# A change to a kernel

A Trainium2 kernel in raw Bass. Each change is traced through the code before it is run; then its result is given, and at the end why.

## The inputs

The reference program's inputs, by name, type and shape:

~~~text
x: float32 [32, 128, 128]
ctx_1024: float32 [32, 128, 128]
L0_xattn_Wi_w: float32 [8, 384]
L0_xattn_Wi_b: float32 [8]
L0_xattn_Wf_w: float32 [8, 384]
L0_xattn_Wf_b: float32 [8]
L0_xattn_gn_w: float32 [128]
L0_xattn_gn_b: float32 [128]
L0_ffn_gate_w: float32 [128, 8]
L0_ffn_w1: float32 [8, 128, 512]
L0_ffn_w2: float32 [8, 512, 128]
L1_xattn_w_q: float32 [128, 1024]
L1_xattn_w_k: float32 [128, 1024]
L1_xattn_w_v: float32 [128, 1024]
L1_xattn_w_o: float32 [1024, 128]
L1_ffn_Win: float32 [128, 64]
L1_ffn_bin_: float32 [64]
L1_ffn_W1: float32 [64, 16]
L1_ffn_b1: float32 [64, 16]
L1_ffn_W2: float32 [64, 16]
L1_ffn_b2: float32 [64]
L1_ffn_Wout: float32 [64, 128]
L1_ffn_bout: float32 [128]
~~~

## The kernel

This version passes the check below. Parts that the changes do not touch are left out, as marked.

~~~python
from contextlib import ExitStack
import concourse.bass as bass
from concourse import mybir
F32 = mybir.dt.float32
F32R = mybir.dt.float32r
BF16 = mybir.dt.bfloat16
U32 = mybir.dt.uint32
ALU = mybir.AluOpType
ACT = mybir.ActivationFunctionType
AX = mybir.AxisListType.X
P = 128
G = 4
T = G * P
H0, D0 = 8, 16
E0, F0 = 8, 512
FC = F0 // P
NU = E0 * FC
H1, D1 = 16, 64
HQ = 4
NK = (H1 // HQ) * G
# ... lines 21 to 28 stand in the diff
    def __init__(self, base, off=0):
        self.base, self.off = base, off
    def count(self, per, n):
# ... lines 32 to 38 left out
        self.sem, self.per = sem, per
    def at(self, g, n=None):
        v = g.count(self.per, self.per if n is None else n)
        return max(v, 0) if isinstance(v, int) else v
# ... lines 43 to 53 left out
def build(nc, x, ctx_in, Wi_w, Wi_b, Wf_w, Wf_b, gn_w, gn_b, gate_w, w1, w2, w_q, w_k, w_v, w_o,
# ... lines 55 to 59 left out
    with ExitStack() as es:
        def sb(name, shape, dt=F32):
            return es.enter_context(nc.sbuf_tensor(name, shape, dt))
# ... lines 63 to 74 stand in the diff
        sel = sb("sel", [ROW2 * 2, 8, P], F32R)
        headmask = sb("headmask", [P, H0])
        expert_no = sb("expert_no", [P, G, E0])
# ... lines 78 to 88 left out
        w1h, w1l = sb("w1h", [P, E0, F0], F32R), sb("w1l", [P, E0, F0], F32R)
        w2h, w2l = sb("w2h", [P, NU, P], F32R), sb("w2l", [P, NU, P], F32R)
        wqk_h, wqk_l = sb("wqk_h", [P, H1, P], F32R), sb("wqk_l", [P, H1, P], F32R)
        wvo_h, wvo_l = sb("wvo_h", [P, H1, P], F32R), sb("wvo_l", [P, H1, P], F32R)
        f_in = sb("f_in", [P, MI * P])
# ... lines 94 to 98 left out
        xhT, cT = sb("xhT", [P, G, P]), sb("cT", [P, G, P])
# ... lines 100 to 103 left out
        mhl = sb("mhl", [ROW2 * 2, G, P], F32R)
        acol, emd = sb("acol", [P, G, H0]), sb("emd", [P, G, H0])
        work = sb("work", [P, 5632])
        qm = work[:, 0:2048].rearrange("p (n h i) -> p n h i", n=2, h=H0)
        ex = work[:, 2048:3072].rearrange("p (n h i) -> p n h i", n=2, h=4)
        pr = work[:, 3072:4608].rearrange("p (n h i) -> p n h i", n=3, h=HQ)
# ... lines 110 to 119 left out
        x2h, x2l = sb("x2h", [P, T], F32R), sb("x2l", [P, T], F32R)
# ... lines 121 to 130 left out
        uh = sb("uh", [P, HQ, T], F32R)
        ul = sb("ul", [P, HQ, T], F32R)
        cA = sb("cA", [P, G, P])
        cTh, cTl = sb("cTh", [P, G, P], F32R), sb("cTl", [P, G, P], F32R)
# ... lines 135 to 137 left out
        pm = sb("pm", [P, 3, 3, HQ])
        xh4T = work[:, 3072:3584]
        fh = work[:, 4608:5632].rearrange("p (n t) -> p n t", n=2)
# ... lines 141 to 169 left out
        d_done, e_added, e_exp = sig("d_done", 2 * G), sig("e_added", 2 * G), sig("e_exp", 2 * G)
        s_done, c_done, h_done = sig("s_done", 2 * G), sig("c_done", 2 * G), sig("h_done", 2 * G)
# ... lines 172 to 181 left out
        up_done, hh_ready, hl_ready = sig("up_done", NU), sig("hh_ready", NU), sig("hl_ready", NU)
        down_done, ymul = sig("down_done", NU), sig("ymul", E0)
        yadd, y_turned, x2_ready = sig("yadd", E0 - 1), sig("y_turned", 1), sig("x2_ready", 1)
        ca_turned, cth_ready, ctl_ready = sig("ca_turned", 1), sig("cth_ready", 1), sig("ctl_ready", 1)
        xh3_ready, xh3_turned = sig("xh3_ready", 1), sig("xh3_turned", 1)
        x3h_ready, x3l_ready = sig("x3h_ready", 1), sig("x3l_ready", 1)
        u_done, uh_ready, ul_ready = sig("u_done", H1), sig("uh_ready", H1), sig("ul_ready", H1)
        v_done, v_ready = sig("v_done", NK), sig("v_ready", NK)
        a_done, a_max, p_sub, p_exp = sig("a_done", NK), sig("a_max", NK), sig("p_sub", NK), sig("p_exp", NK)
# ... lines 191 to 194 left out
        fu_done, fh_ready, fd_done = sig("fu_done", MI), sig("fh_ready", MI), sig("fd_done", MI)
# ... lines 196 to 280 left out
        def _(pool):
# ... lines 282 to 333 left out
            def head_rstd(g, part):
                if part == 0:
                    pool.wait_ge(ln_var[4].sem, ln_var[4].at(g))
                    gp.tensor_tensor(rstd[4][:], sm[:, 5, :], eps_col[:], ALU.add).then_inc(pool_ln[4].sem, 1)
                    pool.wait_ge(pool_ln[4].sem, pool_ln[4].at(g))
                r = rstd[4][:, 8 * part:8 * part + 8]
                gp.tensor_tensor(r, r, neg_half[:, 0:8], ALU.pow).then_inc(ln_rstd[4].sem, 1)
            hb = hn[:].rearrange("p (b h) d -> p b (h d)", b=G)
            row = lambda t: t[:, :].unsqueeze(1).to_broadcast([P, G, P])
# ... lines 343 to 358 left out
            def experts(g, more):
                n = g.shift(1)
                if more:
# ... lines 362 to 364 left out
                if more:
                    masked_queries(n, 1)
                for e in range(2, E0):
                    expert_sum(g, e)
                    if more and e in (3, 4):
                        masked_queries(n, e - 1)
            def attention(g, more):
                n = g.shift(1)
                rsqrt(2, g, mv[2][:, :, 1])
                for k in range(NK):
                    pool.wait_ge(r_ready.sem, r_ready.at(g, k + 1))
                    gp.tensor_tensor(pr[:, k % 3], pr[:, k % 3],
# ... lines 377 to 390 stand in the diff
                pool.wait_ge(stored.sem, stored.at(g.shift(-1)))
                gp.tensor_tensor(x3b[:], x3[:], f_last[:, :].unsqueeze(1).to_broadcast([P, G, P]),
                                 ALU.add).then_inc(x3b_ready.sem, 1)
            def body(g, more, prev):
                experts(g, more)
                attention(g, more)
            def prologue():
# ... lines 398 to 401 left out
                for part in range(4):
                    head_rstd(g, part)
# ... lines 404 to 408 left out
        def _(act):
            sc = nc.scalar
            act.preload_act_table_set("natural_log_exp_and_others")
            def setup():
                act.wait_ge(set_pe, 1)
                sc.activation(wgx[:], TB[:, 0:64], ACT.Copy)
                sc.activation(wgc[:], TB[:, 64:128], ACT.Copy).then_inc(set_act, 1)
                n_pe, n_act = 1, 1
                for w in range(3):
                    for half in range(2):
# ... lines 419 to 421 left out
                        sc.activation(dst, UP[half][:, :], ACT.Copy).then_inc(set_act, 1)
# ... lines 423 to 426 left out
                    for q in range(4):
# ... lines 428 to 430 left out
                        sc.activation(dst, YB[q % 2][:, :].rearrange("p (i d) -> p i d", i=4),
                                      ACT.Copy, scale=scale).then_inc(set_act, 1)
                for e in range(2 * E0):
                    act.wait_ge(stage_in[e % 2], 16 * (e // 2 + 1))
                    hi = w1h[:, e // 2, :] if e % 2 == 0 else w2h[:, FC * (e // 2):FC * (e // 2) + FC, :].rearrange("p c d -> p (c d)")
                    sc.activation(hi, stage[:, e % 2, :], ACT.Copy).then_inc(stage_hi, 1)
            flat = lambda t: t[:].rearrange("p b d -> p (b d)")
            def queries(g):
                act.wait_ge(xh1_turned.sem, xh1_turned.at(g))
                act.wait_ge(s_done.sem, s_done.at(g.shift(-1)))
                sc.activation(flat(xhT), TB[:, :], ACT.Copy).then_inc(xhT_ready.sem, 1)
            def contexts(g):
                act.wait_ge(c_turned.sem, c_turned.at(g))
                act.wait_ge(h_done.sem, h_done.at(g.shift(-1)))
                sc.activation(flat(cT), TB[:, :], ACT.Copy).then_inc(cT_ready.sem, 1)
                sc.activation(caug[:, :, :, 0:D0], c0[:, :, :].rearrange("p b (h d) -> p b h d", h=H0),
                              ACT.Copy).then_inc(caug_ready.sem, 1)
            def gates(g):
# ... lines 449 to 452 left out
                sc.activation(irow[:], TB[0:H0, :], ACT.Identity, bias=gbias[0:H0, :]).then_inc(gates_read.sem, 1)
            def softplus(g):
                act.wait_ge(act_gates.sem, act_gates.at(g, 1))
                sc.activation(trow[:], frow[:], ACT.Abs).then_inc(act_gates.sem, 1)
                act.wait_ge(act_gates.sem, act_gates.at(g, 2))
                sc.activation(trow[:], trow[:], ACT.Exp, scale=-1.0).then_inc(act_gates.sem, 1)
                act.wait_ge(act_gates.sem, act_gates.at(g, 3))
                sc.activation(trow[:], trow[:], ACT.Ln, bias=1.0).then_inc(softplus_ready.sem, 1)
            def columns(g):
                act.wait_ge(acat_turned.sem, acat_turned.at(g))
                act.wait_ge(x1_ready.sem, x1_ready.at(g.shift(-1)))
                tb = TB[:, :].rearrange("p (b r) -> p b r", b=G)
                sc.activation(acol[:], tb[:, :, 0:H0], ACT.Copy)
                sc.activation(emd[:], tb[:, :, ROW2:ROW2 + H0], ACT.Exp, scale=-1.0).then_inc(acol_ready.sem, 1)
            def decayed(g, k):
                act.wait_ge(e_added.sem, e_added.at(g, k + 1))
                sc.activation(ex[:, k % 2], ex[:, k % 2], ACT.Exp).then_inc(e_exp.sem, 1)
            def head_outputs(g, b):
                act.wait_ge(h_done.sem, h_done.at(g, 2 * b + 2))
                sc.activation(hs[:, H0 * b:H0 * b + H0, :].rearrange("p h d -> p (h d)"),
                              HB[:, 0:H0 * (D0 + 1)], ACT.Copy).then_inc(hs_ready.sem, 1)
            def tokens2(g):
                act.wait_ge(xh2_turned.sem, xh2_turned.at(g))
                sc.activation(flat(xh2T), TB[:, :], ACT.Copy).then_inc(xh2T_ready.sem, 1)
            def logits(g):
                act.wait_ge(logits_done.sem, logits_done.at(g))
                sc.activation(logit[:].rearrange("p b e -> p (b e)"), TB[:, 0:G * E0], ACT.Copy).then_inc(logits_read.sem, 1)
            def top_weight(g):
                act.wait_ge(top_diff.sem, top_diff.at(g))
                sc.activation(pe12[:, 1, :], pe12[:, 0, :], ACT.Exp).then_inc(top_exp.sem, 1)
            def tokens4(g):
                act.wait_ge(xh4_turned.sem, xh4_turned.at(g))
                sc.activation(xh4T, TB[:, :], ACT.Copy).then_inc(xh4T_ready.sem, 1)
            def mlp_inner(g, c):
# ... lines 487 to 493 stand in the diff
                for u in range(NU):
                    e = u // FC
                    if u % FC == 0:
# ... lines 497 to 499 left out
                        else:
                            act.wait_ge(ymul.sem, ymul.at(g.shift(-1)))
                        sc.activation(cb[:, e % 2, :], TB[:, :], ACT.Copy).then_inc(cb_ready.sem, 1)
# ... lines 503 to 509 stand in the diff
                        if MLP_AT <= u < MLP_AT + MI:
                            mlp_inner(p, u - MLP_AT)
                    if more:
                        if u == 6:
                            queries(n)
                        elif u == 7:
                            contexts(n)
                        elif u == 9:
                            gates(n)
                        elif u == 10:
# ... lines 520 to 527 stand in the diff
                        act.wait_ge(ca_turned.sem, ca_turned.at(g))
# ... lines 529 to 538 stand in the diff
                        act.wait_ge(pv_done.sem, pv_done.at(g, k - 1))
                    sc.activation(pts[:, k % 2].rearrange("p h i -> p (h i)"), PTB[k % 2][:, :],
                                  ACT.Copy).then_inc(pts_ready.sem, 1)
                def values(k):
                    act.wait_ge(v_done.sem, v_done.at(g, k + 1))
                    if k >= 2:
# ... lines 545 to 573 stand in the diff
                attention(g, more)
            def prologue():
                setup()
# ... lines 577 to 582 left out
                for k in range(2 * G + 1):
                    if k < 2 * G:
                        decayed(g, k)
                    if k >= 2 and k % 2 == 0:
                        head_outputs(g, k // 2 - 1)
# ... lines 588 to 596 left out
        def _(dve):
# ... lines 598 to 600 left out
            def setup():
                dve.wait_ge(set_pool, 3)
                v.tensor_copy(sel[:], selw)
                v.tensor_copy(ident_bf[:], ident[:]).then_inc(fold_in, 1)
# ... lines 605 to 607 left out
                for w in range(3):
# ... lines 609 to 613 left out
                    for q in range(4):
# ... lines 615 to 617 left out
                        v.scalar_tensor_tensor(view(lo), YB[q % 2][:, :].rearrange("p (i d) -> p i d", i=4), scale,
                                               view(hi), ALU.mult, ALU.subtract).then_inc(set_dve, 1)
                for e in range(2 * E0):
# ... lines 621 to 625 left out
                    v.tensor_tensor(lo, stage[:, e % 2, :], hi, ALU.subtract).then_inc(stage_lo, 1)
                dve.wait_ge(ffn_in, 16 * 25)
                v.tensor_copy(b2_rep, b2_col.to_broadcast([64, P])).then_inc(ffn_fold, 1)
# ... lines 629 to 637 left out
                v.tensor_tensor(f_last[:], TB[:, 0:P], bout_row, ALU.add).then_inc(ffn_fold, 1)
            flat = lambda t: t[:].rearrange("p b d -> p (b d)")
            def moments(i, g, src):
                ch = ln_chain[i]
                ch.begin(g)
                for b in range(G):
                    last = v.bn_stats(stats[:, b, :], src[:, b, :])
                ch.link(last)
                v.memset(spare[:, :], 0.0)
                for b in range(G):
                    last = v.bn_aggr(mv[i][:, b, :], stats[:, b, :])
                last.then_inc(ln_var[i].sem, 1)
            def normalise(i, g, src, dst, ready):
                dve.wait_ge(ln_rstd[i].sem, ln_rstd[i].at(g))
                for b in range(G):
                    last = v.tensor_scalar(dst[:, b, :], src[:, b, :], mv[i][:, b, 0:1],
                                           rstd[i][:, b:b + 1], ALU.subtract, ALU.mult)
                last.then_inc(ready.sem, 1)
# ... lines 656 to 661 left out
            def gate_rows(g, part):
                if part == 0:
# ... lines 664 to 666 left out
                    rows.link(v.scalar_tensor_tensor(trow[:], frow[:], 0.0, trow[:], ALU.min, ALU.subtract))
                    rows.link(v.tensor_tensor_scan(frow[:], keep[:], trow[:], 0.0, ALU.mult, ALU.add))
                elif part == 1:
                    rows.link(v.tensor_tensor(acat[0:H0, :], irow[:], frow[:], ALU.subtract))
                    rows.link(v.tensor_tensor_scan(trow[:], drop[:], acat[0:H0, :], 0.0, ALU.add, ALU.max))
                    v.tensor_tensor(acat[ROW2:ROW2 + H0, :], frow[:], trow[:], ALU.add).then_inc(acat_ready.sem, 1)
                else:
                    dve.wait_ge(d_done.sem, d_done.at(g.shift(-1)))
                    mh = flat(mhl)
                    rows.link(v.tensor_scalar(mh[0:H0, :], trow[:], -1.0, None, ALU.mult))
                    rows.link(v.scalar_tensor_tensor(mh[ROW2:ROW2 + H0, :], trow[:], -1.0, mh[0:H0, :],
                                                     ALU.mult, ALU.subtract))
                    rows.end()
            def decay(g, k):
                b, hf = k // 2, k % 2
                if k == 0:
# ... lines 683 to 695 stand in the diff
                wide = lambda ap: ap.unsqueeze(2).to_broadcast([P, R, D0])
                if part == 0:
                    dve.wait_ge(hs_ready.sem, hs_ready.at(g))
                    gn.begin(g)
                    gn.link(v.scalar_tensor_tensor(sm[:, 0, :], hs[:, :, D0], -1.0, hs[:, :, D0], ALU.mult, ALU.max))
                    gn.link(v.tensor_tensor(sm[:, 0, :], sm[:, 0, :], emd[:].rearrange("p b h -> p (b h)"), ALU.max))
                    gn.link(v.tensor_scalar(sm[:, 1, :], sm[:, 0, :], 1e-6, None, ALU.add))
                    gn.link(v.reciprocal(sm[:, 2, :], sm[:, 1, :]))
                    gn.link(v.tensor_tensor(hn[:], hs[:, :, 0:D0], wide(sm[:, 2, :]), ALU.mult))
                elif part == 1:
                    gn.link(v.reduce_sum(sm[:, 3, :], hn[:], AX))
                    gn.link(v.scalar_tensor_tensor(hn[:], wide(sm[:, 3, :]), -1.0 / D0, hn[:], ALU.mult, ALU.add))
                elif part == 2:
                    gn.link(v.tensor_tensor(hq[:], hn[:], hn[:], ALU.mult))
                    gn.link(v.reduce_sum(sm[:, 4, :], hq[:], AX))
                    v.tensor_scalar(sm[:, 5, :], sm[:, 4, :], 1.0 / D0, None, ALU.mult).then_inc(ln_var[4].sem, 1)
                    gn.end()
                else:
                    dve.wait_ge(ln_rstd[4].sem, ln_rstd[4].at(g))
                    v.tensor_tensor(hn[:], hn[:], wide(rstd[4][:, :]), ALU.mult).then_inc(hn_scaled.sem, 1)
# ... lines 716 to 721 left out
            def split_tokens(g):
                dve.wait_ge(xh2T_ready.sem, xh2T_ready.at(g))
                dve.wait_ge(up_done.sem, up_done.at(g.shift(-1)))
                v.tensor_copy(x2h[:], flat(xh2T)).then_inc(dve_split.sem, 1)
                dve.wait_ge(dve_split.sem, dve_split.at(g))
                v.tensor_tensor(x2l[:], flat(xh2T), x2h[:], ALU.subtract).then_inc(x2hl_ready.sem, 1)
            def choose(g, part):
                wide2 = lambda ap: ap.unsqueeze(2).to_broadcast([P, G, E0])
                if part == 0:
# ... lines 731 to 733 left out
                    for b in range(G):
                        last = v.max(top[:, b, :], logit[:, b, :])
                    tp.link(last)
                    v.memset(spare[:, :], 0.0)
                    v.tensor_tensor(pe12[:, 0, :], top[:, :, 1], top[:, :, 0], ALU.subtract).then_inc(top_diff.sem, 1)
                    for b in range(G):
                        last = v.max_index(topi[:, b, :], top[:, b, :], logit[:, b, :])
# ... lines 741 to 754 left out
            def expert_rows(g):
                dve.wait_ge(comb_turned.sem, comb_turned.at(g))
                dve.wait_ge(cb_done.sem, cb_done.at(g.shift(-1)))
                v.tensor_copy(chl[0:E0, :], TB[0:E0, :]).then_inc(dve_chl.sem, 1)
                dve.wait_ge(dve_chl.sem, dve_chl.at(g))
                v.tensor_tensor(chl[ROW2:ROW2 + E0, :], TB[0:E0, :], chl[0:E0, :],
                                ALU.subtract).then_inc(chl_ready.sem, 1)
# ... lines 762 to 764 left out
            def result(g):
                dve.wait_ge(fd_done.sem, fd_done.at(g))
                dve.wait_ge(x3b_ready.sem, x3b_ready.at(g))
                v.tensor_tensor(flat(res), HB[:, :], flat(x3b), ALU.add).then_inc(res_ready.sem, 1)
            def experts(g, more, prev):
                n, p = g.shift(1), g.shift(-1)
                def scale_out(e):
                    dve.wait_ge(down_done.sem, down_done.at(g, FC * e + FC))
                    dve.wait_ge(cb_ready.sem, cb_ready.at(g, e + 1))
                    if e == 0:
                        dve.wait_ge(y_turned.sem, y_turned.at(g.shift(-1)))
                        dst = flat(yacc)
# ... lines 777 to 780 left out
                            dve.wait_ge(yadd.sem, yadd.at(g.shift(-1)))
                        dst = ytmp[:, e % 2, :]
# ... lines 783 to 791 stand in the diff
                            normalise3(p)
                        elif u == MLP_AT + MI + 1:
                            result(p)
                    if more:
                        if u == 2:
                            moments0(n)
                        elif u == 4:
                            normalise0(n)
                        elif 11 <= u <= 13:
                            gate_rows(n, u - 11)
                        if u - 1 in UNIT_AT:
                            weigh(n, UNIT_AT.index(u - 1))
                        if u in UNIT_AT:
                            decay(n, UNIT_AT.index(u))
                    if u == 30:
                        dve.wait_ge(cth_ready.sem, cth_ready.at(g))
                        v.tensor_tensor(flat(cTl), TB[:, :], flat(cTh), ALU.subtract).then_inc(ctl_ready.sem, 1)
# ... lines 809 to 826 stand in the diff
                    dve.wait_ge(p_exp.sem, p_exp.at(g, k + 1))
# ... lines 828 to 865 stand in the diff
                dve.wait_ge(x3_ready.sem, x3_ready.at(g))
                moments(3, g, x3)
            def body(g, more, prev):
                experts(g, more, prev)
                attention(g, more)
            def prologue():
                setup()
                g = Group(0)
                moments0(g)
                normalise0(g)
                for part in range(3):
                    gate_rows(g, part)
                decay(g, 0)
                for k in range(2 * G):
                    if k + 1 < 2 * G:
                        decay(g, k + 1)
                    weigh(g, k)
                for part in range(4):
                    head_norm(g, part)
                moments1(g)
                normalise1(g)
# ... lines 887 to 895 left out
        def _(pe):
            def split(o, lh, ll, rh, rl, start, stop):
                pe.matmul(o, lh, rh, start=start, stop=False)
                pe.matmul(o, lh, rl, start=False, stop=False)
                return pe.matmul(o, ll, rh, start=False, stop=stop)
            def turn(src, signal):
                for b in range(G):
                    last = pe.transpose(TB[:, P * b:P * b + P], src[:, b, :], ident[:])
                last.then_inc(signal.sem, 1)
            def setup():
                pe.wait_ge(fold_in, 2)
                pe.transpose(TB[:, 0:64], wg[:, 0:P], ident[0:64, 0:64])
                pe.transpose(TB[:, 64:128], wg[:, P:2 * P], ident[0:64, 0:64]).then_inc(set_pe, 1)
                n_act = 1
                for w in range(3):
                    pe.wait_ge(proj_in, 16 * (2 if w < 2 else 4))
                    for half in range(2):
                        if w:
                            pe.wait_ge(set_act, n_act - 1 + half if w == 1 else n_act)
                        for i in range(4):
                            c = 4 * half + i
                            col = 1024 * (w % 2) + P * c
                            last = pe.transpose(UP[half][:, P * i:P * i + P], wqk_s[:, col:col + P], ident[:])
                        last.then_inc(set_pe, 1)
# ... lines 920 to 923 left out
                    for q in range(4):
# ... lines 925 to 928 left out
                        for i in range(4):
# ... lines 930 to 936 left out
                            last = pe.matmul(YB[par][:, P * i:P * i + P], lhs, rhs, start=True, stop=True)
                        last.then_inc(set_pe, 1)
                    n_act += 4
                pe.wait_ge(ffn_fold, 1)
                pe.matmul(TB[:, 0:P], b2_rep, wout_s, start=True, stop=True).then_inc(ffn_pe, 1)
                pe.wait_ge(ffn_fold, 3)
            flat = lambda t: t[:].rearrange("p b d -> p (b d)")
            def gates(g):
                pe.wait_ge(cT_ready.sem, cT_ready.at(g))
                pe.matmul(TB[0:64, :], wgx[:], flat(xhT), start=True, stop=False)
                pe.matmul(TB[0:64, :], wgc[:], flat(cT), start=False, stop=True).then_inc(gates_done.sem, 1)
            def turn_rows(g):
                pe.wait_ge(acat_ready.sem, acat_ready.at(g))
                for b in range(G):
                    last = pe.transpose(TB[:, P * b:P * b + P], acat[:, P * b:P * b + P], ident[:])
# ... lines 952 to 971 stand in the diff
                pe.wait_ge(c_done.sem, c_done.at(g, k + 1))
                pe.wait_ge(caug_ready.sem, caug_ready.at(g))
                if hf == 0:
                    pe.wait_ge(hs_ready.sem, hs_ready.at(g, b))
                for i in range(4):
                    h = 4 * hf + i
                    last = pe.matmul(HB[:, h * (D0 + 1):(h + 1) * (D0 + 1)], ex[:, k % 2, i, :],
                                     caug[:, b, h, :], start=True, stop=True)
                last.then_inc(h_done.sem, 1)
            def logits(g):
                pe.wait_ge(xh2T_ready.sem, xh2T_ready.at(g))
                for b in range(G):
                    last = pe.matmul(TB[:, E0 * b:E0 * b + E0], xh2T[:, b, :], wgate[:], start=True, stop=True)
                last.then_inc(logits_done.sem, 1)
            def turn_choice(g):
                pe.wait_ge(logits_read.sem, logits_read.at(g))
                pe.wait_ge(comb_ready.sem, comb_ready.at(g))
                for b in range(G):
                    last = pe.transpose(TB[0:E0, P * b:P * b + P], comb[:, 2, b, :], ident[:])
                last.then_inc(comb_turned.sem, 1)
# ... lines 992 to 1000 stand in the diff
                for b in range(G):
                    last = pe.matmul(HB[:, P * b:P * b + P], fh[:, c % 2, P * b:P * b + P], f_out[:, c, :],
                                     start=(c == 0 and b == 0), stop=(c == MI - 1), skip_group_check=True)
                last.then_inc(fd_done.sem, 1)
            def experts(g, more, prev):
                n, p = g.shift(1), g.shift(-1)
                pe.wait_ge(x2hl_ready.sem, x2hl_ready.at(g))
                def spread(e):
# ... lines 1009 to 1014 left out
                    if more and e == 2:
                        pe.wait_ge(cT_ready.sem, cT_ready.at(n))
                    elif more and e == 3:
                        pe.wait_ge(gates_read.sem, gates_read.at(n))
                        pe.wait_ge(act_gates.sem, act_gates.at(n, 1))
                    elif more and e == 4:
                        pe.wait_ge(acol_ready.sem, acol_ready.at(n))
                    pe.matmul(TB[:, :], sel[:, e, :], chl[:, :], start=True, stop=True).then_inc(cb_done.sem, 1)
                def up(u):
# ... lines 1024 to 1033 stand in the diff
                    pe.wait_ge(hl_ready.sem, hl_ready.at(g, u + 1))
                    if c == 0 and e >= 2:
# ... lines 1036 to 1046 stand in the diff
                            pe.wait_ge(cb_ready.sem, cb_ready.at(g, 1))
                            turn(xg, xh4_turned)
                        if MLP_AT <= u < MLP_AT + MI:
# ... lines 1050 to 1052 left out
                    if more:
# ... lines 1054 to 1057 left out
                        elif u == 7:
# ... lines 1059 to 1061 left out
                        elif u == 9:
                            pe.wait_ge(cb_ready.sem, cb_ready.at(g, 3))
                            gates(n)
                        elif u == 15:
                            pe.wait_ge(cb_ready.sem, cb_ready.at(g, 4))
                            turn_rows(n)
                        if u in UNIT_AT:
                            k = UNIT_AT.index(u)
                            if k == 0 and prev:
# ... lines 1071 to 1098 stand in the diff
                        pe.wait_ge(x3l_ready.sem, x3l_ready.at(g))
                    if b == 0:
                        pe.wait_ge(ul_ready.sem, ul_ready.at(g, HQ * (q + 1)))
                    if k == 1:
                        pe.wait_ge(ymul.sem, ymul.at(g))
                    if k >= 2:
                        pe.wait_ge(p_sub.sem, p_sub.at(g, k - 1))
                    cols = slice(P * b, P * b + P)
                    split(YB[k % 2][:, :].rearrange("p (h j) -> p h j", h=HQ), x3h[:, b, :], x3l[:, b, :],
                          uh[:, :, cols], ul[:, :, cols], True, True).then_inc(a_done.sem, 1)
                def values(k):
# ... lines 1110 to 1118 stand in the diff
                def turn_probs(k):
                    pe.wait_ge(p_ready.sem, p_ready.at(g, k + 1))
                    if k >= 2:
                        pe.wait_ge(pts_ready.sem, pts_ready.at(g, k - 1))
                    for i in range(HQ):
                        last = pe.transpose(PTB[k % 2][:, P * i:P * i + P], pr[:, k % 3, i, :], ident[:])
                    last.then_inc(pt_done.sem, 1)
                def weighted(k):
                    q, b = k // G, k % G
                    if k == 0 and more:
                        pe.wait_ge(hs_ready.sem, hs_ready.at(n))
                    elif k == 0 and prev:
                        pe.wait_ge(res_ready.sem, res_ready.at(g.shift(-1)))
                    pe.wait_ge(pts_ready.sem, pts_ready.at(g, k + 1))
                    pe.wait_ge(v_ready.sem, v_ready.at(g, k + 1))
                    for i in range(HQ):
                        last = pe.matmul(HB[:, P * b:P * b + P], pts[:, k % 2, i, :], vv[:, k % 2, i, :],
# ... lines 1136 to 1167 stand in the diff
                attention(g, more, prev)
            def prologue():
                setup()
# ... lines 1171 to 1180 left out
                for k in range(2 * G + 1):
                    if k < 2 * G:
                        decay(g, k)
                        scores0(g, k)
                    if k >= 1:
                        outputs(g, k - 1)
# ... lines 1187 to 1219 left out
~~~

## The check

Each version is built for the chip and then run in the instruction-level simulator with its race detector on. The run must end, and the outputs must be finite and agree with the reference within bounds. A version can fail by a data race, a semaphore race, a deadlock, NaN or inf, wrong values, a read of memory that it has not written, or a refusal by the build. The simulator fills memory that was never written with NaN and refuses most reads of bytes that still belong to an earlier tile. The race detector takes semaphore waits and drains, with what follows from them, as order. Queue order serves between TensorE's matmuls and transposes, except in the row-tile case below; on another engine it does not order a compute instruction's write after an earlier compute instruction's read, whatever the distance. It also counts as data races, when nothing orders them, two engines on one PSUM bank and 32-partition quadrant, reads included; two matmuls from different row tiles of one tiling mode into one bank and quadrant; and two Pool instructions in which different Q7 cores both read or both write the same 16 partitions, the cores being counted from each operand's start partition. A wait on an engine's compute instruction covers its earlier compute instructions. Most reads of SBUF or PSUM bytes last written under another tensor's name are refused, padding included.

## Change 1, to the kernel above

~~~diff
--- before.py
+++ after.py
@@ -21,8 +21,9 @@
 MI = 8
 ROW2 = 32
 BIG = 1e30
-UNIT_AT = [17, 19, 21, 22, 24, 26, 28, 29]
-HS_AT = {22: 0, 25: 1, 29: 2}
+UNIT_AT = [16, 18, 20, 22, 24, 26]
+LAG = 3
+HS_AT = {21: 0, 25: 1}
 MLP_AT = 5
 EPS = 1e-5
 class Group:
@@ -63,12 +64,12 @@
         def sig(name, per):
             return Signal(es.enter_context(nc.semaphore(name)), per)
         bank = [es.enter_context(nc.psum_tensor(f"bank{i}", [P, T], F32)) for i in range(8)]
-        UP = bank[0:2]
-        YB = bank[2:4]
-        TB = bank[4]
-        DB, SB = bank[5], bank[6]
+        UP = bank[0:3]
+        YB = bank[3:5]
+        TB = bank[5]
+        XB = bank[6]
         HB = bank[7]
-        PTB = [DB, SB]
+        PTB = [XB, UP[2]]
         ident = sb("ident", [P, P])
         ident_bf = sb("ident_bf", [P, P], BF16)
         causal = sb("causal", [P, P], BF16)
@@ -377,14 +378,14 @@
                                      pm[:, k % 3, 2, :].unsqueeze(2).to_broadcast([P, HQ, P]),
                                      ALU.mult).then_inc(p_ready.sem, 1)
                     if more:
-                        if k in (2, 3):
-                            head_rstd(n, 2 * (k - 2))
-                            head_rstd(n, 2 * (k - 2) + 1)
-                        elif k == 4:
+                        if k in (4, 5):
+                            head_rstd(n, 2 * (k - 4))
+                            head_rstd(n, 2 * (k - 4) + 1)
+                        elif k == 6:
                             affine(n)
-                        elif k == 5:
+                        elif k == 7:
                             residual0(n)
-                        elif k == 6:
+                        elif k == 8:
                             rsqrt(1, n, mv[1][:, :, 1])
                 rsqrt(3, g, mv[3][:, :, 1])
                 pool.wait_ge(x3_ready.sem, x3_ready.at(g))
@@ -487,7 +488,7 @@
                 act.wait_ge(fu_done.sem, fu_done.at(g, c + 1))
                 if c >= 2:
                     act.wait_ge(fd_done.sem, fd_done.at(g, c - 1))
-                sc.activation(fh[:, c % 2, :], PTB[c % 2][:, :], ACT.Relu,
+                sc.activation(fh[:, c % 2, :], XB[:, :], ACT.Relu,
                               bias=f_bias[:, c:c + 1]).then_inc(fh_ready.sem, 1)
             def experts(g, more, prev):
                 n, p = g.shift(1), g.shift(-1)
@@ -503,7 +504,7 @@
                     act.wait_ge(up_done.sem, up_done.at(g, u + 1))
                     if u >= 4:
                         act.wait_ge(down_done.sem, down_done.at(g, u - 3))
-                    sc.activation(uh[:, u % 4, :], UP[u % 2][:, :], ACT.Relu).then_inc(hh_ready.sem, 1)
+                    sc.activation(uh[:, u % 4, :], UP[u % 3][:, :], ACT.Relu).then_inc(hh_ready.sem, 1)
                     if prev:
                         if u == 3:
                             tokens4(p)
@@ -520,8 +521,8 @@
                             softplus(n)
                         elif u == 15:
                             columns(n)
-                        if u in UNIT_AT:
-                            decayed(n, UNIT_AT.index(u))
+                        if u - 1 in UNIT_AT:
+                            decayed(n, UNIT_AT.index(u - 1))
                         if u in HS_AT:
                             head_outputs(n, HS_AT[u])
                     if u == 30:
@@ -529,10 +530,9 @@
                         sc.activation(flat(cTh), TB[:, :], ACT.Copy).then_inc(cth_ready.sem, 1)
             def attention(g, more):
                 n = g.shift(1)
-                def key_side(q):
-                    for h in range(HQ * q, HQ * q + HQ):
-                        act.wait_ge(u_done.sem, u_done.at(g, h + 1))
-                        sc.activation(uh[:, h % HQ, :], UP[h % 2][:, :], ACT.Copy).then_inc(uh_ready.sem, 1)
+                def key_side(h):
+                    act.wait_ge(u_done.sem, u_done.at(g, h + 1))
+                    sc.activation(uh[:, h % HQ, :], UP[(h + 1) % 2][:, :], ACT.Copy).then_inc(uh_ready.sem, 1)
                 def turned(k):
                     act.wait_ge(pt_done.sem, pt_done.at(g, k + 1))
                     if k >= 2:
@@ -545,29 +545,40 @@
                         act.wait_ge(pv_done.sem, pv_done.at(g, k - 1))
                     sc.activation(vv[:, k % 2].rearrange("p h i -> p (h i)"), UP[1][:, :],
                                   ACT.Copy).then_inc(v_ready.sem, 1)
+                for h in range(HQ):
+                    key_side(h)
                 if more:
-                    head_outputs(n, G - 1)
-                key_side(0)
+                    head_outputs(n, 2)
                 values(0)
+                if more:
+                    decayed(n, 6)
                 values(1)
                 act.wait_ge(xh3_turned.sem, xh3_turned.at(g))
                 sc.activation(flat(x3h), TB[:, :], ACT.Copy).then_inc(x3h_ready.sem, 1)
-                for k in range(NK + 2):
-                    if k >= 2:
-                        turned(k - 2)
+                if more:
+                    decayed(n, 7)
+                for k in range(NK + LAG):
+                    next_q = k % HQ == HQ - 1 and k < NK - 1
+                    if next_q:
+                        key_side(k + 1)
+                    if k >= LAG:
+                        turned(k - LAG)
                     if k < NK:
                         act.wait_ge(p_sub.sem, p_sub.at(g, k + 1))
                         sc.activation(pr[:, k % 3], pr[:, k % 3], ACT.Exp).then_inc(p_exp.sem, 1)
-                    if k % HQ == HQ - 1 and k < NK - 1:
-                        key_side(k // HQ + 1)
-                    if 2 <= k < NK:
-                        values(k)
+                    if next_q:
+                        for h in range(k + 2, k + 1 + HQ):
+                            key_side(h)
+                    if 2 <= k - 1 < NK:
+                        values(k - 1)
                     if more:
-                        if k == 9:
+                        if k == 1:
+                            head_outputs(n, 3)
+                        elif k == 11:
                             tokens2(n)
-                        elif k == 10:
+                        elif k == 12:
                             logits(n)
-                        elif k == 11:
+                        elif k == 13:
                             top_weight(n)
             def body(g, more, prev):
                 experts(g, more, prev)
@@ -683,13 +694,13 @@
                     dve.wait_ge(acol_ready.sem, acol_ready.at(g))
                 dve.wait_ge(d_done.sem, d_done.at(g, k + 1))
                 dve.wait_ge(h_done.sem, h_done.at(g, k - 1))
-                v.tensor_tensor(ex[:, k % 2], DB[:, :].rearrange("p (h i) -> p h i", h=4),
+                v.tensor_tensor(ex[:, k % 2], XB[:, :].rearrange("p (h i) -> p h i", h=4),
                                 acol[:, b, 4 * hf:4 * hf + 4].unsqueeze(2).to_broadcast([P, 4, P]),
                                 ALU.add).then_inc(e_added.sem, 1)
             def weigh(g, k):
                 dve.wait_ge(s_done.sem, s_done.at(g, k + 1))
                 dve.wait_ge(e_exp.sem, e_exp.at(g, k + 1))
-                v.tensor_tensor(ex[:, k % 2], SB[:, :].rearrange("p (h i) -> p h i", h=4),
+                v.tensor_tensor(ex[:, k % 2], XB[:, :].rearrange("p (h i) -> p h i", h=4),
                                 ex[:, k % 2], ALU.mult).then_inc(c_done.sem, 1)
             def head_norm(g, part):
                 R = G * H0
@@ -783,9 +794,9 @@
                     v.tensor_tensor(dst, YB[e % 2][:, :], cb[:, e % 2, :], ALU.mult).then_inc(ymul.sem, 1)
                 for u in range(NU):
                     dve.wait_ge(hh_ready.sem, hh_ready.at(g, u + 1))
-                    v.scalar_tensor_tensor(ul[:, u % 4, :], UP[u % 2][:, :], 0.0, uh[:, u % 4, :],
+                    v.scalar_tensor_tensor(ul[:, u % 4, :], UP[u % 3][:, :], 0.0, uh[:, u % 4, :],
                                            ALU.max, ALU.subtract).then_inc(hl_ready.sem, 1)
-                    if u % FC == 2 and u > FC:
+                    if u % FC == FC - 1 and u > FC:
                         scale_out(u // FC - 1)
                     if prev:
                         if u == 1:
@@ -809,18 +820,17 @@
                 scale_out(E0 - 1)
             def attention(g, more):
                 n = g.shift(1)
-                def key_side(q):
-                    for h in range(HQ * q, HQ * q + HQ):
-                        dve.wait_ge(uh_ready.sem, uh_ready.at(g, h + 1))
-                        v.tensor_tensor(ul[:, h % HQ, :], UP[h % 2][:, :], uh[:, h % HQ, :],
-                                        ALU.subtract).then_inc(ul_ready.sem, 1)
+                def key_side(h):
+                    dve.wait_ge(uh_ready.sem, uh_ready.at(g, h + 1))
+                    v.tensor_tensor(ul[:, h % HQ, :], UP[(h + 1) % 2][:, :], uh[:, h % HQ, :],
+                                    ALU.subtract).then_inc(ul_ready.sem, 1)
                 def row_max(k):
                     s = YB[k % 2][:, :].rearrange("p (h j) -> p h j", h=HQ)
                     dve.wait_ge(a_done.sem, a_done.at(g, k + 1))
+                    v.reduce_max(pm[:, k % 3, 0, :], s, AX).then_inc(a_max.sem, 1)
+                    dve.wait_ge(a_max.sem, a_max.at(g, k + 1))
                     if k >= 3:
                         dve.wait_ge(pt_done.sem, pt_done.at(g, k - 2))
-                    v.reduce_max(pm[:, k % 3, 0, :], s, AX).then_inc(a_max.sem, 1)
-                    dve.wait_ge(a_max.sem, a_max.at(g, k + 1))
                     v.tensor_tensor(pr[:, k % 3], s, pm[:, k % 3, 0, :].unsqueeze(2).to_broadcast([P, HQ, P]),
                                     ALU.subtract).then_inc(p_sub.sem, 1)
                 def row_sum(k):
@@ -828,38 +838,51 @@
                     v.reduce_sum(pm[:, k % 3, 1, :], pr[:, k % 3], AX).then_inc(p_sum.sem, 1)
                     dve.wait_ge(p_sum.sem, p_sum.at(g, k + 1))
                     v.reciprocal(pm[:, k % 3, 2, :], pm[:, k % 3, 1, :]).then_inc(r_ready.sem, 1)
-                key_side(0)
+                for h in range(HQ):
+                    key_side(h)
                 dve.wait_ge(y_turned.sem, y_turned.at(g))
                 v.tensor_tensor(flat(x2), TB[:, :], flat(x1), ALU.add).then_inc(x2_ready.sem, 1)
                 dve.wait_ge(x2_ready.sem, x2_ready.at(g))
                 moments(2, g, x2)
+                if more:
+                    decay(n, 6)
                 dve.wait_ge(xh4_turned.sem, xh4_turned.at(g.shift(-1)))
                 normalise(2, g, x2, xg, xh3_ready)
+                if more:
+                    weigh(n, 6)
                 dve.wait_ge(x3h_ready.sem, x3h_ready.at(g))
                 v.tensor_tensor(flat(x3l), TB[:, :], flat(x3h), ALU.subtract).then_inc(x3l_ready.sem, 1)
+                if more:
+                    decay(n, 7)
                 for k in range(NK + 1):
+                    next_q = k % HQ == HQ - 1 and k < NK - 1
                     if k < NK:
                         row_max(k)
+                    if next_q:
+                        key_side(k + 1)
                     if k >= 1:
                         row_sum(k - 1)
-                    if k % HQ == HQ - 1 and k < NK - 1:
-                        key_side(k // HQ + 1)
+                    if next_q:
+                        for h in range(k + 2, k + 1 + HQ):
+                            key_side(h)
                     if more:
-                        if k <= 2:
-                            head_norm(n, k)
-                        elif k == 5:
+                        if k == 0:
+                            weigh(n, 7)
+                        elif 2 <= k <= 4:
+                            head_norm(n, k - 2)
+                        elif k == 7:
                             head_norm(n, 3)
-                        elif k == 7:
+                        elif k == 9:
                             moments1(n)
-                        elif k == 8:
+                        elif k == 10:
                             normalise1(n)
-                        elif k == 10:
+                        elif k == 12:
                             split_tokens(n)
-                        elif k == 11:
+                        elif k == 13:
                             choose(n, 0)
-                        elif k == 12:
+                        elif k == 14:
                             choose(n, 1)
-                        elif k == 14:
+                        elif k == 16:
                             expert_rows(n)
                 dve.wait_ge(pv_done.sem, pv_done.at(g))
                 v.tensor_tensor(flat(x3), HB[:, :], flat(x2), ALU.add).then_inc(x3_ready.sem, 1)
@@ -952,20 +975,20 @@
                 last.then_inc(acat_turned.sem, 1)
             def decay(g, k):
                 b, hf = k // 2, k % 2
-                pe.wait_ge(e_added.sem, e_added.at(g, k))
+                pe.wait_ge(c_done.sem, c_done.at(g, k))
                 if k == 0:
                     pe.wait_ge(dve_rows.sem, dve_rows.at(g))
-                pe.matmul(DB[:, :], ident_bf[:], causal[:, :].unsqueeze(1).to_broadcast([P, 4, P]),
+                pe.matmul(XB[:, :], ident_bf[:], causal[:, :].unsqueeze(1).to_broadcast([P, 4, P]),
                           start=True, stop=True)
                 for i in range(4):
-                    last = pe.matmul(DB[:, P * i:P * i + P], sel[:, 4 * hf + i, :], mhl[:, b, :],
+                    last = pe.matmul(XB[:, P * i:P * i + P], sel[:, 4 * hf + i, :], mhl[:, b, :],
                                      start=False, stop=True, skip_group_check=True)
                 last.then_inc(d_done.sem, 1)
             def scores0(g, k):
                 b, hf = k // 2, k % 2
-                pe.wait_ge(c_done.sem, c_done.at(g, k))
+                pe.wait_ge(e_added.sem, e_added.at(g, k + 1))
                 pe.wait_ge(qm_ready.sem, qm_ready.at(g, b + 1))
-                pe.matmul(SB[:, :], cT[:, b, :], qm[:, b % 2, 4 * hf:4 * hf + 4, :].rearrange("p h i -> p (h i)"),
+                pe.matmul(XB[:, :], cT[:, b, :], qm[:, b % 2, 4 * hf:4 * hf + 4, :].rearrange("p h i -> p (h i)"),
                           start=True, stop=True).then_inc(s_done.sem, 1)
             def outputs(g, k):
                 b, hf = k // 2, k % 2
@@ -992,9 +1015,9 @@
             def inner(g, c):
                 if c == 0:
                     pe.wait_ge(xh4T_ready.sem, xh4T_ready.at(g))
-                if c >= 2:
-                    pe.wait_ge(fh_ready.sem, fh_ready.at(g, c - 1))
-                pe.matmul(PTB[c % 2][:, :], f_in[:, P * c:P * c + P], xh4T, start=True,
+                if c:
+                    pe.wait_ge(fh_ready.sem, fh_ready.at(g, c))
+                pe.matmul(XB[:, :], f_in[:, P * c:P * c + P], xh4T, start=True,
                           stop=True).then_inc(fu_done.sem, 1)
             def outer(g, c):
                 pe.wait_ge(fh_ready.sem, fh_ready.at(g, c + 1))
@@ -1024,10 +1047,10 @@
                     e, c = u // FC, u % FC
                     if c == 0:
                         spread(e)
-                    if u >= 2:
-                        pe.wait_ge(hl_ready.sem, hl_ready.at(g, u - 1))
+                    if u >= 3:
+                        pe.wait_ge(hl_ready.sem, hl_ready.at(g, u - 2))
                     cols = slice(P * c, P * c + P)
-                    split(UP[u % 2][:, :], w1h[:, e, cols], w1l[:, e, cols], x2h[:], x2l[:],
+                    split(UP[u % 3][:, :], w1h[:, e, cols], w1l[:, e, cols], x2h[:], x2l[:],
                           True, True).then_inc(up_done.sem, 1)
                 def down(u):
                     e, c = u // FC, u % FC
@@ -1036,11 +1059,11 @@
                         pe.wait_ge(ymul.sem, ymul.at(g, e - 1))
                     split(YB[e % 2][:, :], w2h[:, u, :], w2l[:, u, :], uh[:, u % 4, :], ul[:, u % 4, :],
                           c == 0, c == FC - 1).then_inc(down_done.sem, 1)
-                for u in range(NU + 2):
+                for u in range(NU + 3):
                     if u < NU:
                         up(u)
-                    if u >= 2:
-                        down(u - 2)
+                    if u >= 3:
+                        down(u - 3)
                     if prev:
                         if u == 3:
                             pe.wait_ge(xh4_ready.sem, xh4_ready.at(p))
@@ -1071,28 +1094,26 @@
                                 pe.wait_ge(fh_ready.sem, fh_ready.at(p))
                                 pe.wait_ge(res_ready.sem, res_ready.at(p))
                             decay(n, k)
-                            scores0(n, k)
                             if k:
                                 outputs(n, k - 1)
-                        elif u == 31:
-                            outputs(n, 2 * G - 1)
+                        if u - 1 in UNIT_AT:
+                            scores0(n, UNIT_AT.index(u - 1))
                     if u == 30:
                         pe.wait_ge(ca_in.sem, ca_in.at(g))
                         pe.wait_ge(cb_ready.sem, cb_ready.at(g, E0))
                         turn(cA, ca_turned)
             def attention(g, more, prev):
                 n = g.shift(1)
-                def key_side(q):
-                    for h in range(HQ * q, HQ * q + HQ):
-                        if h == 0:
-                            pe.wait_ge(ctl_ready.sem, ctl_ready.at(g))
-                            pe.wait_ge(hl_ready.sem, hl_ready.at(g))
-                        elif h >= 2:
-                            pe.wait_ge(ul_ready.sem, ul_ready.at(g, h - 1))
-                        if q and h % HQ == 1:
-                            pe.wait_ge(v_ready.sem, v_ready.at(g, HQ * q - 1))
-                        split(UP[h % 2][:, :], wqk_h[:, h, :], wqk_l[:, h, :], flat(cTh), flat(cTl),
-                              True, True).then_inc(u_done.sem, 1)
+                def key_side(h):
+                    if h == 0:
+                        pe.wait_ge(ctl_ready.sem, ctl_ready.at(g))
+                        pe.wait_ge(hl_ready.sem, hl_ready.at(g))
+                    elif h >= 2:
+                        pe.wait_ge(ul_ready.sem, ul_ready.at(g, h - 1))
+                    if h and h % HQ == 0:
+                        pe.wait_ge(v_ready.sem, v_ready.at(g, h - 2))
+                    split(UP[(h + 1) % 2][:, :], wqk_h[:, h, :], wqk_l[:, h, :], flat(cTh), flat(cTl),
+                          True, True).then_inc(u_done.sem, 1)
                 def scores(k):
                     q, b = k // G, k % G
                     if k == 0:
@@ -1110,9 +1131,10 @@
                     q, b = k // G, k % G
                     if k:
                         pe.wait_ge(v_ready.sem, v_ready.at(g, k))
-                    if k == 0 or k % HQ == HQ - 1 and k < NK - 1:
-                        heads = HQ if k == 0 else HQ * (k // HQ + 2)
-                        pe.wait_ge(ul_ready.sem, ul_ready.at(g, heads))
+                    if k == 0:
+                        pe.wait_ge(ul_ready.sem, ul_ready.at(g, HQ - 1))
+                    elif k % HQ == 2 and k < NK - 2:
+                        pe.wait_ge(ul_ready.sem, ul_ready.at(g, HQ * (q + 2) - 1))
                     cols = slice(HQ * q, HQ * q + HQ)
                     split(UP[1][:, :].rearrange("p (h j) -> p h j", h=HQ), cTh[:, b, :], cTl[:, b, :],
                           wvo_h[:, cols, :], wvo_l[:, cols, :], True, True).then_inc(v_done.sem, 1)
@@ -1136,32 +1158,53 @@
                                          start=(k == 0 and i == 0), stop=(q == 3 and i == HQ - 1),
                                          skip_group_check=True)
                     last.then_inc(pv_done.sem, 1)
-                key_side(0)
+                for h in range(HQ):
+                    key_side(h)
                 pe.wait_ge(yadd.sem, yadd.at(g))
                 turn(yacc, y_turned)
+                if more:
+                    decay(n, 6)
+                    outputs(n, 5)
                 values(0)
+                if more:
+                    scores0(n, 6)
                 values(1)
                 pe.wait_ge(x2_ready.sem, x2_ready.at(g))
                 pe.wait_ge(xh3_ready.sem, xh3_ready.at(g))
                 turn(xg, xh3_turned)
-                for k in range(NK + 2):
-                    if k >= 2:
-                        turn_probs(k - 2)
-                    if k < NK:
+                if more:
+                    decay(n, 7)
+                    outputs(n, 6)
+                for k in range(NK + LAG):
+                    next_q = k % HQ == HQ - 1 and k < NK - 1
+                    if k < NK and k % HQ:
                         scores(k)
-                    if k % HQ == HQ - 1 and k < NK - 1:
-                        key_side(k // HQ + 1)
-                    if k >= 2:
-                        weighted(k - 2)
-                    if 2 <= k < NK:
-                        values(k)
+                    if next_q:
+                        key_side(k + 1)
+                    if k >= LAG:
+                        turn_probs(k - LAG)
+                    if k < NK and k % HQ == 0:
+                        scores(k)
+                    if next_q:
+                        key_side(k + 2)
+                        key_side(k + 3)
+                    if k >= LAG:
+                        weighted(k - LAG)
+                    if next_q:
+                        key_side(k + 4)
+                    if 2 <= k - 1 < NK:
+                        values(k - 1)
                     if more:
-                        if k == 9:
+                        if k == 0:
+                            scores0(n, 7)
+                        elif k == 1:
+                            outputs(n, 7)
+                        elif k == 11:
                             pe.wait_ge(xh2_ready.sem, xh2_ready.at(n))
                             turn(xh, xh2_turned)
-                        elif k == 10:
+                        elif k == 12:
                             logits(n)
-                        elif k == 13:
+                        elif k == 15:
                             turn_choice(n)
             def body(g, more, prev):
                 experts(g, more, prev)
~~~

### Trace

1. The diff in order.
 - Constants: `UNIT_AT` becomes six entries 16..26, `LAG = 3`, and `HS_AT` becomes {21:0, 25:1}.
 - Banks: UP = 0..2, YB = 3,4, TB = 5, XB = 6, HB = 7, `PTB = [XB, UP[2]]`. DB and SB are merged into XB.
 - Pool: the next group's norm work moves two steps later.
 - ACT: `mlp_inner` reads XB, UP rotates by 3, `decayed` runs one u later, `key_side` takes one head, units 6 and 7 and head outputs 2 and 3 move into attention.
 - DVE: `decay` and `weigh` both read XB, UP is u % 3, `scale_out` moves to u % 4 == 3, `reduce_max` goes before the `pt_done` wait, and the attention order is new.
 - PE: `decay` waits on c_done, `scores0` waits on e_added(k+1), `inner` uses XB, up/down have lag 3, and attention is interleaved anew.

2. UP rotation in `experts`. `up(u)` waits `hl_ready.at(g, u - 2)`, so hl(u-3) has read the same bank. At u=3, bank 0 waits for hl_ready 1. At u=31, bank 1 waits for 29, which covers u=28. At u=2, UP[2] was last read by the previous group's `turned(15)`. PE waited on pts_ready 16 in `weighted(15)`, so that is ordered.
 The uh slot: ACT at u waits down_done u-3, and PE issues down(u-4) in iteration u-1. `for u in range(NU + 3)` reaches down(31) at 34. No cycle here.

3. `scale_out` timing. At DVE u=7, `scale_out(0)` needs down_done 4, issued in PE iteration 6. At u=31, `scale_out(6)` needs 28, issued in iteration 30. `down(8)` in iteration 11 needs ymul 1, which comes from u=7. This closes.

4. MLP on XB. `inner(c)` waits `fh_ready.at(g, c)`, meaning ACT has read column c-1 out of XB. The last read is at u=12, and `decay(n, 0)` at u=16 waits `fh_ready.at(p)` when prev holds. Ordered.

5. Steady units on XB, k=0: PE `decay` at u=16, DVE `decay` at 16, PE `scores0` at 17 after e_added 1, ACT `decayed` at 17, DVE `weigh` at 17, giving c_done 1. PE `decay(1)` at u=18 waits c_done 1. On DVE, `weigh(0)` at u=17 comes before `decay(1)` at u=18, so the single bank alternates D, S, D, S. Middle, k=3: decay at 22, scores0 and weigh at 23. Last in experts, k=5: 26 and 27. `head_outputs(n,0)` at u=21 needs h_done 2, and outputs(1) is issued at u=20. Closed.

6. Units 6 and 7 in attention. DVE order is decay(6), normalise, weigh(6), decay(7), then weigh(7) at k=0. PE order is decay(6), outputs(5), values(0), scores0(6), values(1), turn, decay(7), outputs(6), then scores0(7) at k=0 and outputs(7) at k=1. Each DVE `weigh` again comes before the next DVE `decay`. `turn_probs(0)` at k=3 writes XB after PE waited c_done 8 in `outputs(7)`. `weighted(0)` writes HB after hs_ready(n), reached by ACT at k=1. Closed.

7. UP in attention. Head h uses UP[(h+1)%2]. `key_side(4)` waits v_ready 2, and values 0 and 1 are the ones issued before it. `values(2)` waits ul_ready 7, which covers head 6 in bank 1; values(6) waits 11, and values(10) waits 15. `key_side(4)` follows scores(3), so its u_done also covers the reads of uh. Iteration 3 runs: PE `turn_probs(0)` releases DVE `row_max(3)`, which releases ACT exp(3). No cycle.

8. `reduce_max` before pt_done: pm slot 0 of k-3 was last read by the subtraction of k-3. `row_sum(k-3)` waited p_exp k-2, which followed that p_sub. Ordered.

9. The prologue calls the same changed functions. Does its order match the new waits? PE:
 `for k in range(2 * G + 1): if k < 2 * G: decay(g, k); scores0(g, k)`, then `outputs(g, k - 1)` when k >= 1.
 DVE, printed and untouched: `decay(g, 0)`, then `for k in range(2 * G): if k + 1 < 2 * G: decay(g, k + 1)`, then `weigh(g, k)`. So DVE runs decay(0), decay(1), weigh(0), decay(2), weigh(1).
 With g = `Group(0)`:
 - PE decay(0) waits c_done 0 and passes; d_done = 1.
 - DVE decay(0) waits d_done 1; e_added = 1.
 - PE scores0(0) waits e_added 1; s_done = 1.
 - ACT decayed(0) gives e_exp = 1, then waits for e_added 2.
 - PE k=1: `pe.wait_ge(c_done.sem, c_done.at(g, k))` needs c_done 1.
 - DVE's next call is decay(1): `dve.wait_ge(d_done.sem, d_done.at(g, k + 1))` needs d_done 2.
 d_done 2 comes only from PE decay(1). c_done 1 comes only from `weigh(0)`, queued on DVE behind decay(1). Neither can move.

10. Could something release the cycle? The old `decay` waited `e_added.at(g, k)`, satisfied at 1 by DVE decay(0), with DB separate from SB, so the DVE order of decay one ahead of weigh worked. No hunk alters that DVE prologue loop or the PE one. The omitted prologue lines stand before and after the loop on PE, none inside it, and on DVE the loop is printed whole. No other printed line increments d_done or c_done.

11. Weighing. The steady-state rotation, the key-side order and the bank sharing all close. The prologue cycle is met on every schedule, before the first group's experts begin, with PE waiting for c_done 1 and DVE for d_done 2. The forecast is a deadlock in the prologue.

Verdict before the run: it deadlocks (chance of passing: 3 in 100).

### Result

The version deadlocked.

~~~text
DeadlockException: Deadlock detected!
simulate(): machine quiescent with 36 timeline(s) still parked — deadlock:
  core 0 I-123: parked on SemWait { wait: SyncWait { sync_type: semaphore, id: 163, ant_name: Some("x1_ready"), wait_mode: sem_ge_imm, wait_value: Some(1), wait_reg: None }, receive_overhead_ns: 0 }
  core 0 I-1965: parked on SemWait { wait: SyncWait { sync_type: semaphore, id: 153, ant_name: Some("d_done"), wait_mode: sem_ge_imm, wait_value: Some(2), wait_reg: None }, receive_overhead_ns: 11 }
  core 0 I-215: parked on SemWait { wait: SyncWait { sync_type: semaphore, id: 156, ant_name: Some("s_done"), wait_mode: sem_ge_imm, wait_value: Some(2), wait_reg: None }, receive_overhead_ns: 35 }
[cut]
~~~

## Trying a fix

Step 9 found this fault. The message's parked wait for `d_done` 2 is DVE's `decay(g, 1)`, queued ahead of `weigh(g, 0)`, whose `c_done` 1 PE's second `decay` needs. The shared bank `XB` requires DVE to weigh each unit before the next decay. The message is cut.

~~~diff
--- before.py
+++ after.py
@@ -899,8 +899,6 @@
                 for part in range(3):
                     gate_rows(g, part)
-                decay(g, 0)
                 for k in range(2 * G):
-                    if k + 1 < 2 * G:
-                        decay(g, k + 1)
+                    decay(g, k)
                     weigh(g, k)
                 for part in range(4):
~~~

DVE now reads `XB` as decay(k), weigh(k), matching PE's `decay`, `scores0` order. `weigh(0)` gives `c_done` 1, which frees PE for `d_done` 2. `decay(2)` needs `h_done` 1 from `outputs(0)`, issued in PE iteration 1, and the later units close likewise. No wait or bank changes. The remaining risk is a fault in experts or attention that the early stop hid, or one resting on a left-out line; the printed orders there appear to close. Chance of passing: 86 in 100.

The patched version passed the check.

The run confirms that the first group's units now finish and that nothing hidden behind the stop fails the check; the patched version was not run on a chip. The patch cures the fault: waits, banks and the change itself stay whole. It gives up the prologue's one-unit look-ahead on DVE, which let DVE add unit k + 1's decay before weighing unit k. One shared bank has no room for that.

## Why change 1 failed

The deciding rule is that two waits on different engines can never be met when the only increment that would meet each one is queued behind the other. It comes from the code. Before the change, the look-ahead was safe because PE `decay` waited for `e_added.at(g, k)` and wrote DB while the scores sat in SB. The Trainium skill's hang guide names an unsatisfiable set of semaphore waits as a usual cause of a kernel hang, so a chip would hang too (not run).

The trace in hindsight. The forecast was right. Step 9 decided it, and step 10 showed that no printed line breaks the cycle. One detail of step 1 is false and changes nothing: head output 3 did not move into attention, since the old code already called `head_outputs(n, G - 1)` there. It only moved later within attention, and of the two only head output 2 came from the experts loop. The patched version keeps the experts and attention code that steps 2 to 8 traced, so its run supports their closings in the simulator: the three-bank UP rotation, XB shared by units, MLP and turned probabilities, and the earlier `reduce_max`. It settles nothing about the chip. Step 10 noted left-out lines, and the run gives no sign that they held a second fault.

To carry over. When two PSUM banks are merged into one and the producer's wait moves to a later consumer signal, walk every caller's call order, the prologue included, for a consumer that still runs one unit ahead.
